# A change to a kernel

A Trainium2 kernel in Tile for eight cores. Each change is traced through the code before it is run; then its result is given, and at the end why.

## The inputs

From the reference program:

~~~python
kernel_name = 'mk_conv_seq_d1_conv_nchw512_3166ad'
_drawn_inputs = setup_float32
def setup_float32(seed: int = 0):
    np.random.seed(seed)
    _w = jnp.asarray
    def _rec_inputs():
        import jax
        import jax.numpy as jnp
        _gk = jax.random.key(0)
        x = 7.22e-05 + 1 * jax.random.normal(jax.random.fold_in(_gk, 1), (16, 512, 32, 32), jnp.float32)
        return x
    x = _rec_inputs()
    def _L0_conv_setup():
        import jax, jax.numpy as jnp
        import numpy as np
        import math
        C = 512
        G = 32
        EPS = 1e-05
        def _group_norm(x, gamma, beta):
            b, c, h, w = x.shape
            xg = x.reshape(b, G, c // G * h * w)
            mu = jnp.mean(xg, axis=-1, keepdims=True)
            var = jnp.var(xg, axis=-1, keepdims=True)
            xn = ((xg - mu) / jnp.sqrt(var + EPS)).reshape(b, c, h, w)
            return xn * gamma[None, :, None, None] + beta[None, :, None, None]
        key = jax.random.key(0)
        ks = jax.random.split(key, 7)
        B, H, W = (16, 32, 32)
        x = jax.random.normal(ks[0], (B, C, H, W), dtype=jnp.float32)
        gamma = jnp.ones((C,), dtype=jnp.float32)
        beta = jnp.zeros((C,), dtype=jnp.float32)
        fan = 1.0 / math.sqrt(C)
        qkv_w = jax.random.uniform(ks[1], (3 * C, C), minval=-fan, maxval=fan, dtype=jnp.float32)
        qkv_b = jax.random.uniform(ks[2], (3 * C,), minval=-fan, maxval=fan, dtype=jnp.float32)
        proj_w = jax.random.uniform(ks[3], (C, C), minval=-fan, maxval=fan, dtype=jnp.float32)
        proj_b = jax.random.uniform(ks[4], (C,), minval=-fan, maxval=fan, dtype=jnp.float32)
        return {'x': x, 'gamma': gamma, 'beta': beta, 'qkv_w': qkv_w, 'qkv_b': qkv_b, 'proj_w': proj_w, 'proj_b': proj_b}
    _L0_conv_all = _L0_conv_setup()
    _L0_conv_in = {k: v for k, v in _L0_conv_all.items() if k in ('gamma', 'beta', 'qkv_w', 'qkv_b', 'proj_w', 'proj_b', )}
    del _L0_conv_all
    return {
        "x": x,
        "L0_conv_gamma": _L0_conv_in["gamma"],
        "L0_conv_beta": _L0_conv_in["beta"],
        "L0_conv_qkv_w": _L0_conv_in["qkv_w"],
        "L0_conv_qkv_b": _L0_conv_in["qkv_b"],
        "L0_conv_proj_w": _L0_conv_in["proj_w"],
        "L0_conv_proj_b": _L0_conv_in["proj_b"],
    }
def setup_float32(seed=0):
    import zlib
    import numpy as np
    out = dict(_drawn_inputs(seed))
    spreads = {'L0_conv_gamma': (1.0, 0.6), 'L0_conv_beta': (0.0, 0.1)}
    factors = {'L0_conv_qkv_b': 3.791}
    for name, (base, spread) in spreads.items():
        noise = np.random.default_rng([zlib.crc32(name.encode()), seed]).standard_normal(out[name].shape)
        drawn = base * np.exp(spread * noise) if base else spread * noise
        out[name] = jnp.asarray(drawn.astype(out[name].dtype))
    for name, factor in factors.items():
        out[name] = (out[name] * factor).astype(out[name].dtype)
    return out
def setup_inputs():
    return {k: jnp.asarray(v).astype(jnp.bfloat16) for k, v in setup_float32(0).items()}
~~~

## The kernel

This version passes the check below.

~~~python
import math
from concourse import mybir, bass
from concourse.libnrt import PhysicalAddress, logical_to_physical_core_id, get_dma_mask_from_physical
ET = mybir.EngineType
AF = mybir.ActivationFunctionType
ALU = mybir.AluOpType
AX = mybir.AxisListType
BF = mybir.dt.bfloat16
F32 = mybir.dt.float32
I32 = mybir.dt.int32
SCALE = 1.0 / math.sqrt(512.0)
EPS = 1e-5
LOG_SUM_MAX = 30.0
def input_shard_spec():
    core = ("core_a", "core_b", "hbm")
    return {
        "x": (core, None, None, None),
        "L0_conv_proj_w": (core, None),
        "L0_conv_proj_b": (core,),
    }
def kernel(tc, ins, outs):
    nc = tc.nc
    out = outs[0]
    x = ins["x"]
    qkv_w, qkv_b = ins["L0_conv_qkv_w"], ins["L0_conv_qkv_b"]
    proj_w, proj_b = ins["L0_conv_proj_w"], ins["L0_conv_proj_b"]
    gamma, beta = ins["L0_conv_gamma"], ins["L0_conv_beta"]
    xr = x[:, :, :, :].rearrange("b (k p) h w -> b p k (h w)", p=128)
    own = out[:, :, :, :].rearrange("(r b) (k p) h w -> b k p r (h w)", p=128, b=2)
    wr = qkv_w[:, :].rearrange("(t k p) c -> t p k c", p=128, t=3)
    br = qkv_b[:].rearrange("(t k p) -> t p k", p=128, t=3)
    from contextlib import ExitStack
    with ExitStack() as es:
        sb = lambda name, bufs: es.enter_context(tc.sbuf_pool(name=name, bufs=bufs))
        const, wp, act2, act1, pp, pq, work, st = (
            sb("const", 1), sb("wp", 1), sb("act2", 2), sb("act1", 1), sb("pp", 2), sb("pq", 2),
            sb("work", 2), sb("st", 8))
        ps_s = es.enter_context(tc.psum_pool(name="ps_s", bufs=2))
        ps_m = es.enter_context(tc.psum_pool(name="ps_m", bufs=3))
        ps_t = es.enter_context(tc.psum_pool(name="ps_t", bufs=1))
        lands = [[const.tile([128, 7, 512], BF, name=f"land{h}{j}") for j in range(4)] for h in range(2)]
        land_aps = [l[:] for hl in lands for l in hl]
        every = const.tile([128, 8, 320], BF, name="every")
        group = [list(range(8))]
        xs = [const.tile([128, 4, 1024], BF, name=f"x{b}") for b in range(2)]
        wqk = wp.tile([128, 4, 2, 512], BF, name="wqk")
        wv = wp.tile([128, 4, 512], BF, name="wv")
        pw = wp.tile([64, 512], BF, name="pw")
        cols = const.tile([128, 4, 4], BF, name="cols")
        wqkr = qkv_w[:, :].rearrange("(t k p) c -> k p t c", p=128, t=3)
        for k in range(2):
            nc.sync.dma_start(out=xs[0][:, k], in_=xr[0][:, k])
        nc.sync.dma_start(out=cols[:, 0], in_=gamma[:].rearrange("(k p) -> p k", p=128))
        nc.sync.dma_start(out=wqk[:, 0], in_=wqkr[0][:, 0:2])
        nc.sync.dma_start(out=cols[:, 1], in_=beta[:].rearrange("(k p) -> p k", p=128))
        for k in range(1, 4):
            nc.sync.dma_start(out=wqk[:, k], in_=wqkr[k][:, 0:2])
        for k in range(2, 4):
            nc.sync.dma_start(out=xs[0][:, k], in_=xr[0][:, k])
        nc.sync.dma_start(out=wv[:], in_=wr[2])
        for k in range(0, 4, 2):
            nc.sync.dma_start(out=xs[1][:, k:k + 2], in_=xr[1][:, k:k + 2])
        for i in range(2):
            nc.gpsimd.dma_start(out=cols[:, 2 + i], in_=br[2 * i])
        nc.gpsimd.dma_start(out=pw[:], in_=proj_w[:, :])
        bprow = const.tile([1, 64], BF, name="bprow")
        nc.gpsimd.dma_start(out=bprow[:], in_=proj_b[:].rearrange("(o f) -> o f", o=1))
        ones = const.tile([128, 128], BF, name="ones")
        ident = const.tile([128, 128], BF, name="ident")
        grp = const.tile([128, 8, 16], F32, name="grp")
        mine = const.tile([128, 320], BF, name="mine")
        gmat = const.tile([128, 4, 512], BF, name="gmat")
        kq = const.tile([128, 4], F32, name="kq")
        mt = const.tile([128, 4, 512], BF, name="mt")
        crow = const.tile([128, 512], BF, name="crow")
        cvec = const.tile([128, 4], F32, name="cvec")
        warm = const.tile([128, 512], BF, name="warm")
        nc.vector.memset(warm[:], 0.0)
        nc.vector.memset(ones[:], 1.0)
        nc.vector.memset(grp[:], 1.0 / 16)
        nc.vector.memset(mine[:, 256:320], 0.0)
        nc.gpsimd.affine_select(out=grp[:], in_=grp[:], compare_op=ALU.is_ge, fill=0.0, base=0,
                                pattern=[[-16, 8], [0, 16]], channel_multiplier=1)
        nc.gpsimd.affine_select(out=grp[:], in_=grp[:], compare_op=ALU.is_ge, fill=0.0, base=15,
                                pattern=[[16, 8], [0, 16]], channel_multiplier=-1)
        nc.gpsimd.affine_select(out=ident[:], in_=ones[:], compare_op=ALU.is_equal, fill=0.0, base=0,
                                pattern=[[-1, 128]], channel_multiplier=1)
        def stats_chunk(b, k, bn, mv, halves=2):
            for j in range(halves):
                nc.vector.bn_stats(out=bn[:, k, j], in_=xs[b][:, k, j * 512:(j + 1) * 512])
            nc.vector.bn_aggr(out=mv[:, k], in_=bn[:, k, 0:halves])
        def stats_sums(b, k, lo, acc):
            junk = work.tile([128, 1024], BF, name="junk")[:, lo:1024]
            src = xs[b][:, k, lo:1024]
            nc.scalar.activation(out=junk, in_=src, func=AF.Copy, scale=1.0 / 1024, accum_out=acc[:, 0:1])
            yield
            nc.scalar.activation(out=junk, in_=src, func=AF.Square, scale=1.0 / 32, accum_out=acc[:, 1:2])
        def moments(mv, ex, ks):
            nc.vector.tensor_tensor(out=ex[:, ks, 1], in0=mv[:, ks, 0], in1=mv[:, ks, 0], op=ALU.mult)
            nc.vector.tensor_copy(ex[:, ks, 0], mv[:, ks, 0])
            nc.vector.tensor_tensor(out=ex[:, ks, 1], in0=ex[:, ks, 1], in1=mv[:, ks, 1], op=ALU.add)
        groups = grp[:].rearrange("p a b -> p (a b)")
        def group_means(ex, ks):
            w = ks.stop - ks.start
            pg = ps_t.tile([128, 4, 2], F32, name="small")[:, 0:w]
            nc.tensor.matmul(pg, lhsT=groups, rhs=ex[:, ks], start=True, stop=True)
            var = work.tile([128, 4], F32, name="var")[:, 0:w]
            nc.scalar.activation(out=var, in_=pg[:, :, 0], func=AF.Square)
            return pg, var
        def affine_begin(gs, var):
            nc.vector.tensor_tensor(out=var, in0=gs[:, :, 1], in1=var, op=ALU.subtract)
            nc.vector.tensor_scalar(out=var, in0=var, scalar1=0.0, scalar2=EPS, op0=ALU.max, op1=ALU.add)
            nc.scalar.activation(out=var, in_=var, func=AF.Ln)
            nc.scalar.activation(out=var, in_=var, func=AF.Exp, scale=-0.5)
        def affine(ex, d, bv, ks):
            means = group_means(ex, ks)
            affine_begin(*means)
            affine_end(*means, d, bv, ks)
        def affine_end(gs, var, d, bv, ks):
            nc.vector.tensor_tensor(out=d[:, ks], in0=cols[:, 0, ks], in1=var, op=ALU.mult)
            nc.vector.tensor_tensor(out=bv[:, ks], in0=gs[:, :, 0], in1=d[:, ks], op=ALU.mult)
            nc.vector.tensor_tensor(out=bv[:, ks], in0=cols[:, 1, ks], in1=bv[:, ks], op=ALU.subtract)
        def normalize(b, ht, k, d, bv, eng=None):
            (eng or nc.vector).tensor_scalar(out=ht[:, k], in0=xs[b][:, k], scalar1=d[:, k:k + 1], scalar2=bv[:, k:k + 1],
                                    op0=ALU.mult, op1=ALU.add)
        def evac(i, dst, src):
            if i % 2:
                nc.vector.tensor_copy(dst, src)
            else:
                nc.scalar.copy(out=dst, in_=src)
        def u_step(ht, pu, n, c2, c1):
            nc.tensor.matmul(pu, lhsT=gmat[:, c1, c2 * 128:(c2 + 1) * 128], rhs=ht[:, c1, n * 512:(n + 1) * 512],
                             start=(c1 == 0), stop=(c1 == 3))
        def u_out(u, pu, n, c2):
            dst = u[:, c2, n * 512:(n + 1) * 512]
            if c2 % 2:
                nc.vector.tensor_scalar(out=dst, in0=pu, scalar1=kq[:, c2:c2 + 1], scalar2=None, op0=ALU.add)
            else:
                nc.scalar.activation(out=dst, in_=pu, func=AF.Identity, bias=kq[:, c2:c2 + 1], scale=1.0)
        def project_u(ht, u, n, c2):
            pu = ps_m.tile([128, 512], F32, name="mm")[:]
            for c1 in range(4):
                u_step(ht, pu, n, c2, c1)
            u_out(u, pu, n, c2)
        def v_mm(ht, m):
            pv = ps_m.tile([128, 512], F32, name="mm")
            for c in range(4):
                nc.tensor.matmul(pv[:], lhsT=ht[:, c, m * 128:(m + 1) * 128], rhs=mt[:, c], start=(c == 0), stop=(c == 3))
            return pv
        def project_v(ht, v, m):
            pv = v_mm(ht, m)
            evac(m, v[:, m], pv[:])
        class Span:
            def __init__(self, ht, u, n0, w):
                self.ht, self.u, self.n0, self.w = ht, u, n0, w
                self.p = (pp if w == 512 else pq).tile([128, 8, w], BF, name=f"p{w}")
                self.q = work.tile([128, 2, w], BF, name=f"q{w}")
            def pair(self, j, between=None, add=True):
                n0, w = self.n0, self.w
                s = ps_s.tile([128, 2, 512], F32, name="s")
                for i in range(2):
                    m = 2 * j + i
                    for c in range(4):
                        if between and (i, c) == (1, 2):
                            between()
                        nc.tensor.matmul(s[:, i, 0:w], lhsT=self.ht[:, c, m * 128:(m + 1) * 128],
                                         rhs=self.u[:, c, n0:n0 + w], start=(c == 0), stop=(c == 3))
                nc.scalar.activation(out=self.p[:, 2 * j:2 * j + 2], in_=s[:, :, 0:w], func=AF.Exp, scale=SCALE)
                if add:
                    self.add(j)
            def add(self, j):
                q, p = self.q, self.p
                if j == 3 and self.w < 512:
                    return
                nc.vector.tensor_tensor(out=q[:, 1 if j else 0], in0=p[:, 2 * j], in1=p[:, 2 * j + 1], op=ALU.add)
                if j:
                    nc.vector.tensor_tensor(out=q[:, 0], in0=q[:, 0], in1=q[:, 1], op=ALU.add)
            def sums(self):
                lp = ps_t.tile([128, 512], F32, name="small")[:, 0:self.w]
                parts = [self.q[:, 0]] + ([self.p[:, 6], self.p[:, 7]] if self.w < 512 else [])
                for i, part in enumerate(parts):
                    nc.tensor.matmul(lp, lhsT=ones[:], rhs=part, start=(i == 0), stop=(i == len(parts) - 1))
                nc.scalar.activation(out=self.ln, in_=lp, func=AF.Ln)
                nc.scalar.activation(out=self.linv, in_=self.ln, func=AF.Exp, scale=-1.0)
            def total(self):
                self.ln = work.tile([128, 512], F32, name="ln")[:, 0:self.w]
                self.linv = work.tile([128, 512], F32, name="linv")[:, 0:self.w]
                self.sums()
            def largest(self, ext):
                nc.vector.tensor_reduce(out=ext, in_=self.ln[0:1], axis=AX.X, op=ALU.max, apply_absolute_value=True)
            def check(self, ext):
                self.total()
                self.largest(ext)
            def redo(self):
                ht, u, p = self.ht, self.u, self.p
                for t in range(self.w // 128):
                    n0 = self.n0 + t * 128
                    def scores(i):
                        s = ps_t.tile([128, 512], F32, name="small")
                        for c in range(4):
                            nc.tensor.matmul(s[:], lhsT=u[:, c, n0:n0 + 128], rhs=ht[:, c, i * 512:(i + 1) * 512],
                                             start=(c == 0), stop=(c == 3))
                        return s
                    mx = work.tile([128, 2], F32, name="mx")
                    for i in range(2):
                        nc.vector.tensor_reduce(out=mx[:, i:i + 1], in_=scores(i)[:], axis=AX.X, op=ALU.max)
                    nc.vector.tensor_tensor(out=mx[:, 0:1], in0=mx[:, 0:1], in1=mx[:, 1:2], op=ALU.max)
                    nc.vector.tensor_scalar(out=mx[:, 0:1], in0=mx[:, 0:1], scalar1=-SCALE, scalar2=None, op0=ALU.mult)
                    pn = work.tile([128, 1024], BF, name="junk")
                    for i in range(2):
                        nc.scalar.activation(out=pn[:, i * 512:(i + 1) * 512], in_=scores(i)[:], func=AF.Exp, scale=SCALE,
                                             bias=mx[:, 0:1])
                    for m in range(8):
                        tp = ps_t.tile([128, 128], BF, name="small")
                        nc.tensor.transpose(tp[:], pn[:, m * 128:(m + 1) * 128], ident[:])
                        nc.vector.tensor_copy(p[:, m, t * 128:(t + 1) * 128], tp[:])
                for j in range(4):
                    self.add(j)
                self.sums()
        def raise_flag(ext):
            flag = work.tile([1, 1], I32, name="flag")
            nc.vector.tensor_scalar(out=flag[:], in0=ext, scalar1=LOG_SUM_MAX, scalar2=None, op0=ALU.is_gt)
            return flag
        def guard(flag, span, again=()):
            rv = nc.values_load(flag[0:1, 0:1], engines=(ET.PE, ET.Activation, ET.DVE), min_val=0, max_val=1)
            with tc.If(rv > 0):
                span.redo()
                for v, ob, po in again:
                    av_mm(span, v, ob, po)
        def open_collective(n):
            return tc.collective(replica_groups=group, shared_outs=land_aps, sems=n, alternate_barrier_sems=True)
        def send(cc, sem, land, first, b, span, ob, o):
            dst = own[b, ob][:, :, span.n0:span.n0 + span.w]
            for arm in tc.SwitchCoreId([ET.Pool, ET.SP], n=256):
                base = arm.logical - arm.logical % 8
                rank = arm.logical % 8
                phys = lambda r: logical_to_physical_core_id(base + r, arm.node_id_4)
                t = PhysicalAddress.from_phys(phys(0), node_id=arm.node_id_4)
                if rank:
                    cc.remote_dma(land[:, rank - 1], o, remote_sem=sem, pid=t.pnc, routing_id=t.rid,
                                  dma_engine_mask=get_dma_mask_from_physical(arm.pa.phys, t.phys))
                else:
                    if first:
                        cc.wait_entry_barrier(synchronizes=land_aps)
                    tot = sum(get_dma_mask_from_physical(phys(r), t.phys).bit_count() for r in range(1, 8))
                    cc.wait_inc(sem, tot, acquire=[land])
                    nc.sync.dma_start(out=dst[:, 0], in_=o)
                    nc.sync.dma_start(out=dst[:, 1:8], in_=land)
        def av_mm(span, v, ob, po, ms=range(8)):
            for m in ms:
                nc.tensor.matmul(po, lhsT=v[:, m, ob * 128:(ob + 1) * 128], rhs=span.p[:, m],
                                 start=(m == 0), stop=(m == 7))
        def av_out(cc, b, span, ob, po):
            n0, w = span.n0, span.w
            t = work.tile([128, 512], F32, name="t")[:, 0:w]
            nc.vector.tensor_tensor(out=t, in0=po, in1=span.linv, op=ALU.mult)
            o = st.tile([128, 512], BF, name="o")[:, 0:w]
            nc.vector.scalar_tensor_tensor(out=o, in0=t, scalar=cvec[:, ob:ob + 1], in1=xs[b][:, ob, n0:n0 + w],
                                           op0=ALU.add, op1=ALU.add)
            if w == 512:
                k, land = n0 // 512 * 4 + ob, lands[n0 // 512][ob][:]
            else:
                k = n0 // 256 * 4 - 4 + ob
                land = lands[1][k // 2 - 2][:].rearrange("p r (a f) -> p a r f", a=2)[:, k % 2]
            send(cc, cc.sems[k], land, k == 0, b, span, ob, o)
        def attend(cc, b, span, v, ob):
            po = ps_m.tile([128, 512], F32, name="mm")[:, 0:span.w]
            av_mm(span, v, ob, po)
            av_out(cc, b, span, ob, po)
        with tc.manual_schedule(engines={ET.PE, ET.Activation, ET.DVE}):
            nc.scalar.preload_act_table_set("natural_log_exp_and_others")
            wps = ps_m.tile([128, 512], F32, name="mm")
            for _ in range(9):
                nc.tensor.matmul(wps[:], lhsT=warm[:, 0:128], rhs=warm[:], start=True, stop=True)
            mv = work.tile([128, 4, 2], F32, name="mv")
            bn = work.tile([128, 4, 2, 6], F32, name="bn")
            acc = work.tile([128, 2, 2], F32, name="acc")
            ex = work.tile([128, 4, 2], F32, name="ex")
            d = work.tile([128, 4], F32, name="d")
            bv = work.tile([128, 4], F32, name="bv")
            gps = [ps_s.tile([128, 2, 512], F32, name="s") for _ in range(2)]
            h0 = act2.tile([128, 4, 1024], BF, name="h")
            def gram(o):
                for c in range(4):
                    nc.tensor.matmul(gps[c // 2][:, c % 2], lhsT=wqk[:, o, 0, c * 128:(c + 1) * 128], rhs=wqk[:, o, 1],
                                     start=(o == 0), stop=(o == 3))
            def gram_out(c):
                nc.scalar.copy(out=gmat[:, c], in_=gps[c // 2][:, c % 2])
            for _ in stats_sums(0, 0, 0, acc[:, 0]):
                pass
            stats_chunk(0, 1, bn, mv)
            nc.vector.tensor_copy(ex[:, 0], acc[:, 0])
            moments(mv, ex, slice(1, 2))
            gram(0)
            affine(ex, d, bv, slice(0, 2))
            for o in range(1, 4):
                gram(o)
            for c in range(4):
                gram_out(c)
            normalize(0, h0, 0, d, bv)
            normalize(0, h0, 1, d, bv, nc.gpsimd)
            stats_chunk(0, 2, bn, mv)
            moments(mv, ex, slice(2, 3))
            stats_chunk(0, 3, bn, mv, 1)
            u0 = act1.tile([128, 4, 1024], BF, name="u")
            wide = []
            pus = [ps_m.tile([128, 512], F32, name="mm")[:] for _ in range(3)]
            for c1 in range(4):
                for k in range(7):
                    if (c1, k) == (0, 5):
                        means = group_means(ex, slice(2, 3))
                        sums = stats_sums(0, 3, 512, acc[:, 1])
                        next(sums)
                        affine_begin(*means)
                        moments(mv, ex, slice(3, 4))
                        next(sums, None)
                        affine_end(*means, d, bv, slice(2, 3))
                        normalize(0, h0, 2, d, bv)
                        nc.vector.scalar_tensor_tensor(out=ex[:, 3], in0=ex[:, 3], scalar=0.5, in1=acc[:, 1], op0=ALU.mult,
                                                       op1=ALU.add)
                    if (c1, k) == (2, 1):
                        affine(ex, d, bv, slice(3, 4))
                        normalize(0, h0, 3, d, bv)
                    if (c1, k) == (3, 0):
                        kqp = ps_t.tile([128, 4], F32, name="small")
                        for c in range(4):
                            for o in range(4):
                                nc.tensor.matmul(kqp[:, c:c + 1], lhsT=wqk[:, o, 1, c * 128:(c + 1) * 128], rhs=cols[:, 2, o:o + 1],
                                                 start=(o == 0), stop=(o == 3))
                        nc.vector.tensor_copy(kq[:], kqp[:])
                    if k == len(pus):
                        wide.append(ps_s.tile([128, 2, 512], F32, name="s"))
                        pus += [wide[-1][:, 0], wide[-1][:, 1]]
                    u_step(h0, pus[k], k // 4, k % 4, c1)
            for k in range(7):
                u_out(u0, pus[k], k // 4, k % 4)
            project_u(h0, u0, 1, 3)
            pwT = wp.tile([128, 4, 64], BF, name="pwT")
            tps = ps_t.tile([128, 4, 64], BF, name="small")
            for k in range(4):
                nc.tensor.transpose(tps[:, k], pw[:, k * 128:(k + 1) * 128], ident[:64, :64])
            nc.vector.tensor_copy(pwT[:], tps[:])
            mv = work.tile([128, 4, 2], F32, name="mv")
            bn = work.tile([128, 4, 2, 6], F32, name="bn")
            ext = work.tile([1, 2], F32, name="ext")
            a0 = Span(h0, u0, 0, 512)
            a0.pair(0)
            stats_chunk(1, 0, bn, mv)
            mps = ps_m.tile([128, 4, 64], F32, name="mm")
            for c in range(4):
                for o in range(4):
                    nc.tensor.matmul(mps[:, c], lhsT=wv[:, o, c * 128:(c + 1) * 128], rhs=pwT[:, o],
                                     start=(o == 0), stop=(o == 3))
            rps = ps_t.tile([1, 64], F32, name="small")
            for o in range(4):
                nc.tensor.matmul(rps[:], lhsT=cols[:, 3, o:o + 1], rhs=pwT[:, o], start=(o == 0), stop=(o == 3))
            nc.vector.tensor_copy(mine[:, 0:256], mps[:].rearrange("p a b -> p (a b)"))
            nc.vector.tensor_tensor(out=mine[0:1, 256:320], in0=rps[:], in1=bprow[:], op=ALU.add)
            with tc.collective(replica_groups=group, shared_outs=[every[:]], sems=1, alternate_barrier_sems=True) as cc:
                inc = cc.remote_dma_broadcast_einops(every[:], mine[:], remote_sem=cc.sems[0], repeat="R p f -> S p R f")
                cc.wait_inc(cc.sems[0], inc, acquire=[every[:]])
            stats_chunk(1, 1, bn, mv)
            a0.pair(1)
            stats_chunk(1, 2, bn, mv)
            a0.pair(2)
            stats_chunk(1, 3, bn, mv)
            a0.pair(3)
            ex = work.tile([128, 4, 2], F32, name="ex")
            moments(mv, ex, slice(0, 4))
            d = work.tile([128, 4], F32, name="d")
            bv = work.tile([128, 4], F32, name="bv")
            h1 = act2.tile([128, 4, 1024], BF, name="h")
            a1 = Span(h0, u0, 512, 512)
            a1.pair(0)
            a1.pair(1, lambda: affine(ex, d, bv, slice(0, 4)))
            for k in range(4):
                nc.vector.tensor_copy(mt[:, k].rearrange("p (r f) -> p r f", r=8), every[:, :, k * 64:(k + 1) * 64])
            normalize(1, h1, 0, d, bv)
            normalize(1, h1, 1, d, bv)
            a1.pair(2)
            a0.check(ext[:, 0:1])
            flag = raise_flag(ext[:, 0:1])
            normalize(1, h1, 2, d, bv)
            a1.pair(3)
            nc.vector.tensor_copy(crow[:].rearrange("p (r f) -> p r f", r=8), every[:, :, 256:320])
            v0 = act1.tile([128, 8, 512], BF, name="v")
            for m in range(2):
                project_v(h0, v0, m)
            guard(flag, a0)
            project_v(h0, v0, 2)
            normalize(1, h1, 3, d, bv)
            a1.check(ext[:, 1:2])
            flag = raise_flag(ext[:, 1:2])
            for m in range(3, 5):
                project_v(h0, v0, m)
            cps = ps_t.tile([128, 4], F32, name="small")
            for k in range(4):
                nc.tensor.matmul(cps[:, k:k + 1], lhsT=crow[:, k * 128:(k + 1) * 128], rhs=ones[:, 0:1], start=True,
                                 stop=True)
            nc.vector.tensor_copy(cvec[:], cps[:])
            for m in range(5, 7):
                project_v(h0, v0, m)
            pv = v_mm(h0, 7)
            guard(flag, a1)
            evac(7, v0[:, 7], pv[:])
            u1 = act1.tile([128, 4, 1024], BF, name="u")
            with open_collective(8) as cc:
                for n in range(2):
                    for c2 in range(4):
                        project_u(h1, u1, n, c2)
                        if c2 % 2:
                            attend(cc, 0, a0, v0, 2 * n + c2 // 2)
                b0 = Span(h1, u1, 0, 512)
                for j in range(4):
                    attend(cc, 0, a1, v0, j)
                    b0.pair(j)
            v1 = act1.tile([128, 8, 512], BF, name="v")
            ext = work.tile([1, 2], F32, name="ext")
            for m in range(3):
                project_v(h1, v1, m)
            b0.check(ext[:, 0:1])
            flag = raise_flag(ext[:, 0:1])
            for m in range(3, 7):
                project_v(h1, v1, m)
            pv = v_mm(h1, 7)
            guard(flag, b0)
            evac(7, v1[:, 7], pv[:])
            with open_collective(12) as cc:
                b1, b2 = Span(h1, u1, 512, 256), Span(h1, u1, 768, 256)
                ext = work.tile([1, 2], F32, name="ext")
                attend(cc, 1, b0, v1, 0)
                attend(cc, 1, b0, v1, 1)
                b1.pair(0)
                b1.pair(1)
                attend(cc, 1, b0, v1, 2)
                b1.pair(2)
                b1.pair(3)
                po = ps_m.tile([128, 512], F32, name="mm")
                av_mm(b0, v1, 3, po[:], range(4))
                b1.check(ext[:, 0:1])
                flag = raise_flag(ext[:, 0:1])
                av_mm(b0, v1, 3, po[:], range(4, 8))
                av_out(cc, 1, b0, 3, po[:])
                po = ps_m.tile([128, 512], F32, name="mm")[:, 0:256]
                av_mm(b1, v1, 0, po)
                b2.pair(0, add=False)
                guard(flag, b1, again=[(v1, 0, po)])
                av_out(cc, 1, b1, 0, po)
                b2.add(0)
                b2.pair(1)
                attend(cc, 1, b1, v1, 1)
                b2.pair(2)
                b2.pair(3)
                attend(cc, 1, b1, v1, 2)
                po = ps_m.tile([128, 512], F32, name="mm")[:, 0:256]
                b2.check(ext[:, 1:2])
                flag = raise_flag(ext[:, 1:2])
                av_mm(b1, v1, 3, po)
                av_out(cc, 1, b1, 3, po)
                po = ps_m.tile([128, 512], F32, name="mm")[:, 0:256]
                av_mm(b2, v1, 0, po)
                guard(flag, b2, again=[(v1, 0, po)])
                av_out(cc, 1, b2, 0, po)
                for ob in range(1, 4):
                    attend(cc, 1, b2, v1, ob)
~~~

## The check

Each version is built for the chip and then run in the instruction-level simulator with its race detector on. The run must end, and the outputs must be finite and agree with the reference within bounds. A version can fail by a data race, a semaphore race, a deadlock, NaN or inf, wrong values, a read of memory that it has not written, or a refusal by the build. The simulator fills memory that was never written with NaN and refuses most reads of bytes that still belong to an earlier tile. Tile gives a tile its slot at its first write; tiles of one tag take their slots in the order in which the code first writes them, while other ready work may be reordered; a deadlock over slots is found when the kernel is built.

## Change 1, to the kernel above

~~~diff
--- before.py
+++ after.py
@@ -100,9 +100,9 @@
             nc.vector.tensor_copy(ex[:, ks, 0], mv[:, ks, 0])
             nc.vector.tensor_tensor(out=ex[:, ks, 1], in0=ex[:, ks, 1], in1=mv[:, ks, 1], op=ALU.add)
         groups = grp[:].rearrange("p a b -> p (a b)")
-        def group_means(ex, ks):
+        def group_means(ex, ks, pg=None):
             w = ks.stop - ks.start
-            pg = ps_t.tile([128, 4, 2], F32, name="small")[:, 0:w]
+            pg = (pg or ps_t.tile([128, 4, 2], F32, name="small"))[:, ks]
             nc.tensor.matmul(pg, lhsT=groups, rhs=ex[:, ks], start=True, stop=True)
             var = work.tile([128, 4], F32, name="var")[:, 0:w]
             nc.scalar.activation(out=var, in_=pg[:, :, 0], func=AF.Square)
@@ -115,9 +115,11 @@
         def affine(ex, d, bv, ks):
             means = group_means(ex, ks)
             affine_begin(*means)
-            affine_end(*means, d, bv, ks)
+            for _ in affine_end(*means, d, bv, ks):
+                pass
         def affine_end(gs, var, d, bv, ks):
             nc.vector.tensor_tensor(out=d[:, ks], in0=cols[:, 0, ks], in1=var, op=ALU.mult)
+            yield
             nc.vector.tensor_tensor(out=bv[:, ks], in0=gs[:, :, 0], in1=d[:, ks], op=ALU.mult)
             nc.vector.tensor_tensor(out=bv[:, ks], in0=cols[:, 1, ks], in1=bv[:, ks], op=ALU.subtract)
         def normalize(b, ht, k, d, bv, eng=None):
@@ -307,19 +309,26 @@
             pus = [ps_m.tile([128, 512], F32, name="mm")[:] for _ in range(3)]
             for c1 in range(4):
                 for k in range(7):
-                    if (c1, k) == (0, 5):
-                        means = group_means(ex, slice(2, 3))
+                    if (c1, k) == (1, 0):
                         sums = stats_sums(0, 3, 512, acc[:, 1])
                         next(sums)
-                        affine_begin(*means)
+                        pg = ps_t.tile([128, 4, 2], F32, name="small")
+                        mean2 = group_means(ex, slice(2, 3), pg)
+                        next(sums, None)
+                        affine_begin(*mean2)
                         moments(mv, ex, slice(3, 4))
-                        next(sums, None)
-                        affine_end(*means, d, bv, slice(2, 3))
-                        normalize(0, h0, 2, d, bv)
                         nc.vector.scalar_tensor_tensor(out=ex[:, 3], in0=ex[:, 3], scalar=0.5, in1=acc[:, 1], op0=ALU.mult,
                                                        op1=ALU.add)
-                    if (c1, k) == (2, 1):
-                        affine(ex, d, bv, slice(3, 4))
+                    if (c1, k) == (1, 5):
+                        mean3 = group_means(ex, slice(3, 4), pg)
+                        end2 = affine_end(*mean2, d, bv, slice(2, 3))
+                        next(end2)
+                        affine_begin(*mean3)
+                        for _ in end2:
+                            pass
+                        normalize(0, h0, 2, d, bv)
+                        for _ in affine_end(*mean3, d, bv, slice(3, 4)):
+                            pass
                         normalize(0, h0, 3, d, bv)
                     if (c1, k) == (3, 0):
                         kqp = ps_t.tile([128, 4], F32, name="small")
~~~

### Trace

1. Hunks in order.
- `group_means` gains `pg=None`. The slice of the `small` PSUM tile changes from `[:, 0:w]` to `[:, ks]`.
- `affine` now drains `affine_end` with a `for` loop.
- `affine_end` becomes a generator with one `yield` after the write of `d[:, ks]`.
- In the u0 loop, the block at (0, 5) moves to (1, 0). It allocates one `small` tile `pg` and runs chunk 2's means and both halves of chunk 3's sums.
- The block at (2, 1) moves to (1, 5). It runs chunk 3's means into the same `pg`, then finishes the affine of both chunks and normalizes both.
- Buffers touched: `pg` (tag `small`, 1 slot), `var` (2 slots), `junk` (2 slots), `ex`, `acc`, `d`, `bv`, `h0`.

2. Slice shapes. The tile is [128, 4, 2] F32. For `slice(0, 2)` and `slice(0, 4)`, `[:, ks]` equals the old `[:, 0:w]`. For `slice(2, 3)` the output is [128, 1, 2] at fp32 columns 4–5 (bytes 16–23); for `slice(3, 4)` it is columns 6–7 (bytes 24–31). `rhs=ex[:, ks]` is [128, 1, 2], so the shapes match. `var` is cut to `[:, 0:1]`, and `gs[:, :, 1]` is [128, 1]. Columns 0–3 of the shared tile are neither written nor read. All of it fits one 2 KiB bank at 4-byte alignment.

3. The expression `pg or ps_t.tile(...)`. At (1, 0) and (1, 5) a tile object is passed; elsewhere it is None. The printed lines define no truth test for a tile, so an ordinary object counts as true. Even a false value would allocate a fresh tile whose own slice is written and read. The returned `pg` is what `affine_begin` and `affine_end` use.

4. Generators. Does any call leave work undone? `affine` exhausts its generator. `end2` is advanced once, which emits `d[:, 2]`, and then the `for _ in end2` loop emits both `bv` writes before `normalize(0, h0, 2, d, bv)`. The `mean3` generator is exhausted before `normalize(0, h0, 3, d, bv)`. No other caller of `affine_end` exists. `next(sums)` emits the Copy with `accum_out=acc[:, 0:1]`; `next(sums, None)` emits the Square into `acc[:, 1:2]`.

5. Producers before consumers, at (1, 0).
- `ex[:, 2]` comes from `moments(mv, ex, slice(2, 3))`, before the loop.
- `moments(mv, ex, slice(3, 4))` reads `mv[:, 3]`, filled by `stats_chunk(0, 3, bn, mv, 1)`.
- The `scalar_tensor_tensor` reads `acc[:, 1]` after both activations, and writes the final `ex[:, 3]`.
- At (1, 5) the second matmul reads that `ex[:, 3]`.
The 0.5 weighting of the half-chunk statistics is unchanged.

6. Does h0 arrive in time? Trip c1=0 reads chunk 0, normalized before the loop. Trip c1=1 reads chunk 1, which the Pool queue writes. Trip c1=2, k=0 reads chunk 2 and c1=3, k=0 reads chunk 3; both `normalize` calls now stand at (1, 5), ahead of each in program order. A dependency is therefore recorded for each read.

7. Does `start=True` of chunk 3's matmul destroy chunk 2's mean? `bv[:, 2]` reads `gs[:, :, 0]`, column 4, after that matmul wrote columns 6–7. The Trainium skill's PSUM page states that the first-matmul flag clears the written bits over the bank and quadrants, not the data, and that unwritten bytes remain readable by VectorE. No later accumulation falls on columns 4–5, since each group is one matmul with start and stop. The value survives. The `kqp` block has the same pattern: four start groups in one bank, with all columns read afterwards.

8. Bank conflict between engines on that bank. Could PE's second matmul meet ACT's or DVE's read of chunk 2's means? The matmul needs `ex[:, 3]`, written by a DVE instruction queued behind the `subtract` that reads `gs[:, :, 1]`. The VectorE queue is strict FIFO according to the Trainium skill's PSUM page, and Tile also makes same-bank accesses by two engines within a tensor wait. ACT's Square for `mean2` finished earlier, because the subtract consumes its `var`.

In the other direction, `next(end2)` reads only `cols` and `var`. The later `bv[:, 2]` read follows chunk 3's subtract, which waits for ACT's Square, which waits for the matmul. DVE's PSUM reads also follow ACT's, through `var`. So every pair is ordered.

9. Slots of `small`, one slot. The tile of `affine(..., slice(0, 2))` has its last read in its `affine_end`, before the loop. `pg` is first written at (1, 0) and last read by `affine_end(*mean3, ...)` at (1, 5). `kqp` is first written at (3, 0). No other `small` tile is written between (1, 0) and (1, 5): the u steps there use `ps_m` and `ps_s`. The wait for the slot points backwards only.

10. Slots of `var`, two slots. In order: `affine`'s `var`, `mean2`'s, `mean3`'s. `mean2`'s lives until `next(end2)`, after `group_means` for chunk 3 has written the third. The third takes the first one's slot, free since `affine_end` before the loop. Two live tiles fit two slots. `junk` has two allocations here, hence no pressure.

11. Manual order on PE, ACT and DVE: can a cycle form?
- PE: mean2 matmul, five u steps of c1=1, mean3 matmul, two u steps, then c1=2.
- ACT: Copy, Square(mean2), Square(sums), Ln, Exp, Square(mean3), Ln, Exp.
- DVE: subtract, clamp, `moments`, `scalar_tensor_tensor`, `d2`, subtract(mean3), clamp, `bv2`, normalize 2, `d3`, `bv3`, normalize 3.
ACT's first Ln waits for the clamp, which waits for Square(mean2). `d2` waits for the first Exp, which needs only the clamp. The mean3 matmul waits for `scalar_tensor_tensor`, which needs Square(sums). `d3` waits for the second Exp, which needs only the second clamp. Every wait points to earlier text.

12. The `wide` allocations. `k == len(pus)` holds at k=3 and k=5 of c1=0, giving seven slots for k=0..6. The moved block no longer shares trip (0, 5) with an allocation, and `gps` is drained by `gram_out` before the loop. In `a1.pair(1, lambda: affine(...))` the drained generator emits the same instructions as before.

13. Weighing. No fault was found. The riskiest new access is the read of chunk 2's mean from `pg` after chunk 3's `start=True` matmul in the same bank. It closes because only bits are cleared, the columns are disjoint, and chunk 3's `subtract` stands before `bv2` on DVE. The forecast is a pass; the remaining doubt is the truth test of a tile.

Verdict before the run: it passes the check (chance of passing: 92 in 100).

### Result

The version passed the check.

## Why change 1 passed

A near version deadlocked:

~~~text
concourse.bass_interp.DeadlockException: Deadlock detected!
Tile small_283 (needed by I-284, InstMatmult from kernel.py::106) is waiting for a slot of tag 'small' (without tag= or offset=, a tile's tag is its name) of pool 'ps_t' (bufs=1); all of that tag's slots are held by small_265.
If the tiles on a line above must be live at the same time, raise bufs= for their tag or give some of them another tag.
Core 0, ins I-286, InstActivation from kernel.py::108 deadlocked waiting for instruction I-284, InstMatmult from kernel.py::106 to complete in instruction I-286
[cut]
~~~

From that version to this one:

~~~diff
--- before.py
+++ after.py
@@ -101,7 +101,7 @@
             nc.vector.tensor_tensor(out=ex[:, ks, 1], in0=ex[:, ks, 1], in1=mv[:, ks, 1], op=ALU.add)
         groups = grp[:].rearrange("p a b -> p (a b)")
-        def group_means(ex, ks, pool=ps_t, name="small"):
+        def group_means(ex, ks, pg=None):
             w = ks.stop - ks.start
-            pg = pool.tile([128, 4, 2], F32, name=name)[:, 0:w]
+            pg = (pg or ps_t.tile([128, 4, 2], F32, name="small"))[:, ks]
             nc.tensor.matmul(pg, lhsT=groups, rhs=ex[:, ks], start=True, stop=True)
             var = work.tile([128, 4], F32, name="var")[:, 0:w]
@@ -313,5 +313,6 @@
                         sums = stats_sums(0, 3, 512, acc[:, 1])
                         next(sums)
-                        mean2 = group_means(ex, slice(2, 3))
+                        pg = ps_t.tile([128, 4, 2], F32, name="small")
+                        mean2 = group_means(ex, slice(2, 3), pg)
                         next(sums, None)
                         affine_begin(*mean2)
@@ -320,5 +321,5 @@
                                                        op1=ALU.add)
                     if (c1, k) == (1, 5):
-                        mean3 = group_means(ex, slice(3, 4))
+                        mean3 = group_means(ex, slice(3, 4), pg)
                         end2 = affine_end(*mean2, d, bv, slice(2, 3))
                         next(end2)
~~~

It holds because both group means share one PSUM tile. The code's `ps_t` has `bufs=1`, so tag `small` has one slot.

At (1, 5) the DVE order is `next(end2)`, chunk 3's `affine_begin`, and only then the rest of `end2`. That rest holds the last read of chunk 2's mean, `in0=gs[:, :, 0]`. So chunk 2's tile must stay live past chunk 3's matmul. The line `mean3 = group_means(ex, slice(3, 4), pg)` makes that matmul write columns 6–7 of the tile already held, while `[:, ks]` leaves chunk 2 in columns 4–5.

The near version called `group_means(ex, slice(3, 4))` and asked for a second `small` tile. Its message says that `small_283`, needed by matmul I-284, waits for the slot held by `small_265`, and that activation I-286 waits for I-284. Likely `small_265` is chunk 2's tile and I-286 is chunk 3's Square. Its `var` feeds the subtract that stands before the releasing read on DVE, which closes the cycle; that part of the message is cut.

Sharing the bank is safe for the data: the Trainium skill's PSUM page says that the first-matmul flag clears written bits, not data.

On a chip. No chip run of this version is shown, and a pass in the simulator leaves that open.

The trace in hindsight. Step 9 decided it: one `small` tile lives from (1, 0) to the end of `mean3`'s affine, and no other is written meanwhile. Step 13 ranked the bank's written bits as the riskiest point, but the near run shows that it was the slot.

Step 3 is false where it says "Even a false value would allocate a fresh tile whose own slice is written and read". With a false `pg`, chunk 3's matmul would need a second `small` tile while chunk 2's is still to be read by `bv[:, 2]`, and would wait for ever, as in the near version.

Step 3's truth test was a guess about the builder. The pass settles it: the passed tile was taken. Steps 2, 10, 11 and 12 recount correctly.

To carry over. When a change interleaves two uses of a one-slot tag under a fixed engine order, check whether the last read of the first tile stands behind work that needs the second tile's first write. If it does, put that read ahead of that work, or give the two results one shared tile with disjoint columns or another slot.
